# A change to a kernel

A Trainium2 kernel in raw Bass. Each change is traced through the code before it is run; then its result is given, and at the end why.

## The inputs

From the reference program:

~~~python
kernel_name = 'mk_vit_tower_d1_tok_img1024_r4_97afcf'
~~~

The reference program's inputs, by name, type and shape:

~~~text
x: float32 [16, 256, 256, 1]
L0_tok_Wa: float32 [1024, 1]
L0_tok_ba: float32 [1]
L0_tok_Wd1: float32 [3072, 3]
L0_tok_bd1: float32 [3]
L0_tok_Wd2: float32 [12288, 3]
L0_tok_bd2: float32 [3]
L0_tok_Wd3: float32 [49152, 3]
L0_tok_bd3: float32 [3]
L0_attn_W1: float32 [256, 768]
L0_attn_b1: float32 [768]
L0_attn_Wp: float32 [256, 256]
L0_attn_bp: float32 [256]
L0_ffn_Wp1: float32 [256, 128]
L0_ffn_bp1: float32 [128]
L0_ffn_Wp2: float32 [128, 8]
L0_ffn_bp2: float32 [8]
L0_ffn_W1: float32 [8, 256, 512]
L0_ffn_b1: float32 [8, 512]
L0_ffn_W2: float32 [8, 512, 256]
L0_ffn_b2: float32 [8, 256]
L0_ffn_Wo: float32 [256, 256]
L0_ffn_bo: float32 [256]
~~~

## The kernel

This version passes the check below. Parts that the changes do not touch are left out, as marked.

~~~python
from contextlib import ExitStack
import numpy as np
import concourse.bass as bass
from concourse import mybir
F32 = mybir.dt.float32
F32R = mybir.dt.float32r
BF16 = mybir.dt.bfloat16
U32 = mybir.dt.uint32
ALU = mybir.AluOpType
ACT = mybir.ActivationFunctionType
AX = mybir.AxisListType.X
P = 128
B, S, E = 16, 256, 256
H, D = 16, 16
NX, FF, NAV = 8, 512, 128
TT, CH, FT = S // P, E // P, FF // P
EPS = 1e-5
BLK = S // 8
IPT = P // BLK
TILES = B // IPT
UPI = 2
HU = H // UPI
UNITS = B * UPI
GH = 4
SLOTS = 6
KQ = SLOTS * D
KM = KQ + 2
RING = 4
BIG = -1.0e6
LVL = ((4, 128), (2, 64), (1, 32))
LW = [3 * r * c for r, c in LVL]
WD_OFF = [0, 3 * LW[0], 3 * (LW[0] + LW[1]), 3 * sum(LW)]
CONSTANTS = 12 + IPT
WD_W = 3 * sum(LW) + LVL[2][0] * LVL[2][1]
ARENA = 16960
WX_W = CH * FF + FT * E + FT + CH
def tower(nc, x, wd, bd, w1, bqk, bv, wp, bp, wp1, bp1, wp2, bp2, wx, wo, bo, out):
    bounce = nc.dram_tensor("bounce", [RING, 2, 3, P, S], BF16).ap()
    with ExitStack() as ctx:
        def sb(name, shape, dt=F32):
            return ctx.enter_context(nc.sbuf_tensor(name, shape, dt))
        def sem(name):
            return ctx.enter_context(nc.semaphore(name))
        S1 = ctx.enter_context(nc.psum_tensor("S1", [P, 1536], F32))
        S2 = ctx.enter_context(nc.psum_tensor("S2", [P, 1536], F32))
        PO = ctx.enter_context(nc.psum_tensor("PO", [P, 512], F32))
        PM = ctx.enter_context(nc.psum_tensor("PM", [P, 512], F32))
# ... lines 48 to 52 left out
        half = sb("half", [P, 2])
        stat = sb("stat", [P, 2, TT, 6])
        mv = sb("mv", [P, 2, TT, 2])
        ve = sb("ve", [P, 2, TT])
        rstd = sb("rstd", [P, 2, TT])
        xn = sb("xn", [P, 2, TT, E])
# ... lines 59 to 64 left out
        def sb(name, shape, dt=F32):
            return early.enter_context(nc.sbuf_tensor(name, shape, dt))
        QP = sb("QP", [P, RING, HU, S], BF16)
        KP = sb("KP", [P, RING, HU, S], BF16)
        arena = sb("arena", [P, ARENA])
        cur = [0]
        def carve(n):
            a = arena[:, cur[0]:cur[0] + n]
            cur[0] += n
            return a
# ... lines 75 to 82 left out
        QF = sb("QF", [P, 2, 2, S])
        QR = sb("QR", [P, 2, 2, S])
        QB = sb("QB", [P, 2, 2, 3, S], BF16)
        Va = sb("Va", [P, 2, TT, H, D, 2])
        PT = sb("PT", [P, 2, 1536])
        OS = sb("OS", [P, 2, 2, S])
        AU = sb("AU", [P, 2, S])
        SC = sb("SC", [P, 2, S])
        AC = sb("AC", [P, RING, S])
# ... lines 92 to 94 left out
        X = carve(8 * E)
        ALO = [flat4(QF)] + [carve(2 * r * c) for r, c in LVL[1:]]
        AHI = [flat4(QR)] + [carve(2 * r * c) for r, c in LVL[1:]]
        SLO = [AC[:, :, :].rearrange("p a b -> p (a b)")] + [carve(2 * r * c) for r, c in LVL[1:]]
        SHI = [flat4(OS)] + [carve(2 * r * c) for r, c in LVL[1:]]
        DT = [carve(n) for n in LW]
        GT = [carve(n) for n in LW]
        AA = [carve(r * c) for r, c in LVL]
        GA = [carve(r * c) for r, c in LVL]
        RX = carve(8 * E)
        WD = carve(WD_W)
# ... lines 106 to 117 left out
        def late(name, n, dt=F32R):
            return [ctx.enter_context(nc.sbuf_tensor(f"{name}{b}", [P, n], dt))[:, :] for b in range(2)]
        wH = late("wH", CH * FF + FT * E)
        wL = late("wL", CH * FF + FT * E)
        gH, gL = late("gH", FT * S), late("gL", FT * S)
        rH, rL = late("rH", CH * S), late("rL", CH * S)
# ... lines 124 to 126 left out
        FARENA = ARENA - 2 * (2 * FT * S + 2 * CH * S) - 2 * CH * E
        farena = ctx.enter_context(nc.sbuf_tensor("farena", [P, FARENA], F32))
        cur[0] = 0
        def carve(n):
            a = farena[:, cur[0]:cur[0] + n]
            cur[0] += n
            return a
        WX = [carve(WX_W) for _ in range(2)]
        WB = [carve(FT + CH) for _ in range(2)]
        gT = [carve(FT * S) for _ in range(2)]
        fin = [carve(TT * E) for _ in range(2)]
        wo_sb = carve(CH * E)
        bo3 = carve(E)
        wp1_sb = carve(CH * NAV)
        wp2_sb = carve(NX)
        bp1_sb = carve(1)
# ... lines 143 to 207 left out
        act_turn = sem("act_turn")
        sp_turn = sem("sp_turn")
        f_w = sem("f_w")
# ... lines 211 to 221 left out
        f_idr = sem("f_idr")
        f_wx1 = [sem(f"f_wx1{b}") for b in range(2)]
        f_wx2 = [sem(f"f_wx2{b}") for b in range(2)]
        f_rh = sem("f_rh")
        f_stat = sem("f_stat")
        f_rstd = sem("f_rstd")
        f_xn = sem("f_xn")
        f_base = sem("f_base")
        f_tr = sem("f_tr")
        f_xh = sem("f_xh")
        f_xt = sem("f_xt")
        f_wb = sem("f_wb")
# ... lines 234 to 237 left out
        f_ge = sem("f_ge")
        f_gh = sem("f_gh")
        f_wo = sem("f_wo")
        f_u = sem("f_u")
        f_g = sem("f_g")
        f_d = sem("f_d")
        f_r = sem("f_r")
        f_y = sem("f_y")
        f_fin = sem("f_fin")
        f_out = [sem(f"f_out{b}") for b in range(2)]
        def need(eng, s, v):
            if not isinstance(v, int) or v > 0:
                eng.wait_ge(s, v)
        def h_row(n, tt):
            return hN[:, bass.ds(n * TT + tt, 1), :].rearrange("p o e -> p (o e)")
        def bcast(ap, shape):
            return ap.to_broadcast(shape)
        FIRST, LAST = -3 * UPI, UNITS + 1
        LOOP0, LOOPS = 4, 5
        ROUTE0 = LOOP0 + 4 * LOOPS
        NR = B // 2
        def slots(eng, body, router):
            for u in range(FIRST + 3, LOOP0):
                body(u, u // 2, u, 0)
            with eng.Fori(0, LOOPS) as it:
                for k in range(4):
                    body(it * 4 + (LOOP0 + k), it * 2 + (LOOP0 + k) // 2, k, it + LOOP0 // RING)
            for u in range(ROUTE0, UNITS - 1):
                body(u, u // 2, u, 0)
                router(0, u - ROUTE0)
        def last_slot(body, u):
            body(u, u // 2, u, 0)
        def images(eng, body, count, done=0):
            turns = (B - 2) // 2
            for n in range(done, 2):
                body(n, n, 0)
            with eng.Fori(max(done // 2, 1), turns) as it:
                for b in range(2):
                    body(it * 2 + b, b, it)
            for n in range(turns * 2, count):
                body(n, n % 2, n // 2)
        def nothing(t):
            pass
        def tiles(eng, gates, synthesis, slot, split=nothing):
            def first(i):
                slot(FIRST + i, (FIRST + i) // 2, FIRST + i, 0)
# ... lines 284 to 296 left out
        def first_tile(t):
            return isinstance(t, int) and t == 0
        def last_tile(t):
            return isinstance(t, int) and t == TILES - 1
        fr, fc = LVL[0]
        VROWS = 5
# ... lines 303 to 306 left out
        def rows_out(eng, need_eng, t):
            need_eng(s_recd, t + 1)
            need_eng(s_recp, t + 1)
            for i in range(IPT):
                for tt in range(TT):
                    p0 = BLK * i + BLK // TT * tt
                    eng.dma_start(h_row(t * IPT + i, tt),
                                  RX[p0:p0 + BLK // TT, :].rearrange("p (r e) -> p r e", r=8)).then_inc(s_h0, 16)
        def columns_merged(eng, r0, r1):
            lo, hi = slo3[:, r0:r1, :], shi3[:, r0:r1, :]
            eng.tensor_tensor(rx3[:, r0:r1, 0::2], lo, hi, ALU.add)
            return eng.tensor_tensor(rx3[:, r0:r1, 1::2], lo, hi, ALU.subtract)
        def unit_ok(u):
            return not isinstance(u, int) or 0 <= u < UNITS
        def image_ok(n):
            return not isinstance(n, int) or 0 <= n < B
        def y_ps(b):
            return (S1 if b == 0 else S2)[:, 1024:1536]
        block = ctx.enter_context(nc.Block())
        @block.gpsimd
        def _(pool):
            pool.memset(ident[:, :], 0.0).then_inc(s_cst, 1)
            pool.memset(identb[:, :], 0.0).then_inc(s_cst, 1)
            pool.memset(maskb[:, :], 0.0).then_inc(s_cst, 1)
            pool.memset(blkones[:, :], 0.0).then_inc(s_cst, 1)
            pool.memset(half[:, :], -0.5).then_inc(s_cst, 1)
            for l in range(3):
                pool.memset(wscale[:, 3 * l:3 * l + 3], 0.25 ** (l + 1)).then_inc(s_cst, 1)
# ... lines 335 to 344 left out
            def slot(u, n, k, lap):
# ... lines 346 to 348 left out
                if unit_ok(w):
                    need(pool, s_hi, w + 1)
                    need(pool, s_lo, w - 1)
                    pool.tensor_tensor(QR[:, odd, :, :], QF[:, odd, :, :], QB[:, odd, :, 0, :],
                                       ALU.subtract).then_inc(s_r1, 1)
                if unit_ok(u):
                    select(u, 1)
# ... lines 356 to 368 left out
            def select(u, g):
                need(pool, s_exp, u * 2 + (g + 1))
                pool.sem_inc(s_turn, 1)
                pt = PT[:, g, :]
                for v in (pt[:, 0:1024].rearrange("p (h q) -> p h q", h=GH)[:, :, 0:P],
                          pt[:, 1024:1536].rearrange("p (h q) -> p h q", h=GH)):
                    pool.affine_select(out=v, in_=v, compare_op=ALU.is_ge, fill=0.0, base=0,
                                       pattern=[[0, GH], [1, P]], channel_multiplier=-1).then_inc(s_sel, 1)
            def high_columns(t):
                need(pool, s_x, (t + 1) * 16)
                pool.tensor_tensor(ahi3, x3[:, :, 0::2], x3[:, :, 1::2], ALU.subtract).then_inc(s_xfree, 1)
            def high_details(t):
                if not first_tile(t):
                    need(pool, s_gate, t * 10)
                need(pool, s_xfree, (t + 1) * 2)
                pool.tensor_tensor(d4[:, 1], ahi3[:, 0::2, :], ahi3[:, 1::2, :], ALU.add).then_inc(s_dhi, 1)
                pool.tensor_tensor(d4[:, 2], ahi3[:, 0::2, :], ahi3[:, 1::2, :], ALU.subtract).then_inc(s_dhi, 1)
            def tile_gates(t):
                need(pool, s_part, t * 4 + 1)
                need(pool, s_dhi, (t + 1) * 2)
                w0 = WD_OFF[0] + 2 * LW[0]
                pool.tensor_tensor(PT[:, 1, 0:LW[0]], DT[0], WD[:, w0:w0 + LW[0]], ALU.mult).then_inc(s_prod, 1)
# ... lines 391 to 413 left out
            def split_w1(t):
                pool.wait_ge(s_w1, 1)
                pool.tensor_tensor(w1L[:, :, :, :], w1_sb, w1H[:, :, :, :], ALU.subtract).then_inc(s_w1, 1)
            tiles(pool, tile_gates, tile_synthesis, slot, split_w1)
            def router(part_, step):
                if step == 1:
                    need(pool, f_lst, part_ + 1)
                    pool.tensor_tensor(lrstd[0:NR, :], lve[0:NR, :], half[0:NR, 0:1], ALU.pow).then_inc(f_lrs, 1)
            def split_1(n, b):
                need(pool, f_h1, n + 1)
                pool.tensor_tensor(wL[b][:, W1_], WX[b][:, W1_], wH[b][:, W1_], ALU.subtract).then_inc(f_l1, 1)
            def split_2(n, b):
                need(pool, f_h2, n + 1)
                pool.tensor_tensor(wL[b][:, W2_], WX[b][:, W2_], wH[b][:, W2_], ALU.subtract).then_inc(f_l2, 1)
            def deviation(n, b):
                need(pool, f_stat, n + 1)
                pool.tensor_tensor(rstd[:, b, :], ve[:, b, :], half[:, :], ALU.pow).then_inc(f_rstd, 1)
            def residual(n, b):
                need(pool, f_xn, (n + 1) * TT)
                for tt in range(TT):
                    a = h_row(n, tt)
                    pool.tensor_tensor(a, a, xn[:, b, tt, :], ALU.add).then_inc(f_base, 1)
            def ffn(n, b, m):
                if not isinstance(n, int) or n + 2 < B:
                    deviation(n + 2, b)
                split_2(n + 1, 1 - b)
                if not isinstance(n, int) or n + 2 < B:
                    split_1(n + 2, b)
                    residual(n + 2, b)
            slots(pool, slot, router)
            deviation(0, 0)
            split_1(0, 0)
            deviation(1, 1)
            last_slot(slot, UNITS - 1)
            split_2(0, 0)
            split_1(1, 1)
            residual(0, 0)
            residual(1, 1)
            ffn(0, 0, 0)
            deviation(3, 1)
            residual(3, 1)
            pool.wait_ge(f_base, 4 * TT)
            router(1, 1)
            pool.wait_ge(f_lrs, 2)
            split_2(2, 0)
# ... lines 459 to 463 left out
        def _(sp):
            def need_sp(s, v):
                need(sp, s, v)
                if not isinstance(v, int):
                    sp.sem_inc(sp_turn, 1)
            sp.dma_start(X, x[0]).then_inc(s_x, 16)
            for part_, c0, c1 in ((s_wdc, WD_OFF[1], WD_W), (s_wd, 0, WD_OFF[1])):
                for i in range(IPT):
                    sp.dma_start(WD[BLK * i:BLK * i + BLK, c0:c1], wd[:, c0:c1]).then_inc(part_, 16)
            sp.dma_start(bdt, bcast(bd, [P, 10])).then_inc(s_wd, 16)
            sp.wait_ge(s_xfree, 2)
            sp.dma_start(X, x[1]).then_inc(s_x, 16)
            sp.dma_start(w1_sb, w1).then_inc(s_wts, 16)
            sp.dma_start(wp_sb[:, :, :], wp).then_inc(s_wts, 16)
            sp.dma_start(bqk_sb[:, :, :], bqk).then_inc(s_wts, 16)
            sp.dma_start(bv_sb[:, :], bcast(bv, [P, E])).then_inc(s_wts, 16)
            sp.dma_start(bp_sb[:, :], bcast(bp, [P, E])).then_inc(s_wts, 16)
            def tile(t):
                if not first_tile(t) and not last_tile(t):
                    need_sp(s_xfree, (t + 1) * 2)
                    src = x[t + 1] if isinstance(t, int) else x[bass.ds(t + 1, 1)].rearrange("o p c -> (o p) c")
                    sp.dma_start(X, src).then_inc(s_x, 16)
            def slot(u, n, k, lap):
                v, w = u + 1, u + 3
# ... lines 488 to 493 left out
                if unit_ok(w):
# ... lines 495 to 497 left out
                    for o, dst, plan in ((0, QP, ((0, 0, 3, 3), (3, 0, 2, 2), (5, 0, 1, 1))),
                                         (1, KP, ((0, 0, 1, 3), (3, 1, 1, 2), (5, 2, 1, 1)))):
                        for at, part0, parts, count in plan:
                            src = bounce[r, o, part0:part0 + parts].rearrange("s (d h) t -> (s d) (h t)", h=HU)
                            if parts < count:
                                src = bounce[r, o, part0:part0 + 1].rearrange(
                                    "s (d h) t -> s d (h t)", h=HU).to_broadcast([count, D, HU * S])
                            sp.dma_start(dst[at * D:(at + count) * D, r, :, :], src).then_inc(s_qp[r], 16)
                if isinstance(u, int) and u == -1:
                    rows_out(sp, need_sp, TILES - 1)
# ... lines 508 to 514 left out
            def router(part_, step):
                if step == 0:
                    if part_ == 0:
                        sp.wait_ge(s_h0, 16 * B * TT)
                        sp.dma_start(wo_sb, wo).then_inc(f_w, 16)
                        sp.dma_start(bo3, bcast(bo, [P, E])).then_inc(f_w, 16)
                        sp.dma_start(wp1_sb, wp1).then_inc(f_w, 16)
                        sp.dma_start(wp2_sb, wp2).then_inc(f_w, 16)
                        sp.dma_start(bp1_sb, bp1).then_inc(f_w, 16)
                        sp.dma_start(bp2_sb[0:NR, :], bcast(bp2, [NR, NX])).then_inc(f_w, 16)
                    sp.wait_ge(s_h2, (part_ + 1) * NR)
                    i0 = part_ * NR * TT
                    sp.dma_start(lastr[0:NR, :], hN[P - 1:P, i0 + 1:i0 + NR * TT:TT, :]).then_inc(f_last, 16)
                if step == 5:
                    sp.wait_ge(f_idx, part_ + 1)
                    sp.dma_start(idxr[:, part_ * NR:(part_ + 1) * NR], idx8[:, part_, 0:1]).then_inc(f_idr, 16)
                    sp.wait_ge(f_idr, 16 * (part_ + 1))
                    if part_ == 0:
                        for n in range(2):
                            load_expert(n, n)
            def load_expert(n, b):
                e = sp.value_load(idxr[0:1, bass.ds(n, 1)], min_val=0, max_val=NX - 1)
                src = wx[bass.ds(e, 1)].rearrange("o p c -> (o p) c")
                need_sp(f_l1, n - 1)
                sp.dma_start(WX[b][:, W1_], src[:, W1_]).then_inc(f_wx1[b], 16)
                need_sp(f_l2, n - 1)
                need_sp(f_wb, n - 1)
                sp.dma_start(WX[b][:, CH * FF:WX_W], src[:, CH * FF:WX_W]).then_inc(f_wx2[b], 16)
            def store(n, b):
                need_sp(f_fin, (n + 1) * TT)
                sp.dma_start(out[bass.ds(n, 1)].rearrange("o (t p) e -> p (o t) e", p=P),
                             fin[b].rearrange("p (t e) -> p t e", t=TT)).then_inc(f_out[b], 16)
            def ffn(n, b, m):
                if not isinstance(n, int) or n > 0:
                    store(n - 1, 1 - b)
                if not isinstance(n, int) or n + 3 < B:
                    load_expert(n + 3, 1 - b)
# ... lines 552 to 571 left out
        def _(act):
            def need_act(s, v):
                need(act, s, v)
                act.sem_inc(act_turn, 1)
            dt3, gt3 = ([m[l].rearrange("p (k n) -> p k n", k=3) for l in range(3)] for m in (DT, GT))
            def tile_gates(t):
                need(act, s_prod, t + 1)
                nc.scalar.activation(PT[:, 1, 0:LW[0]], PT[:, 1, 0:LW[0]], ACT.Copy, scale=0.5,
                                     accum_out=part[:, 2:3]).then_inc(s_psum, 1)
# ... lines 581 to 629 left out
            def exponential(u, g):
                need(act, s_p2, u * 2 + (g + 1))
                need(act, s_pv, u * 2 + (g - 1))
                nc.scalar.activation(PT[:, g, :], S2[:, :], ACT.Exp, scale=float(D) ** -0.5).then_inc(s_exp, 1)
            def split_w1(t):
                nc.scalar.copy(w1H[:, :, :, :], w1_sb).then_inc(s_w1, 1)
            tiles(act, tile_gates, tile_synthesis, slot, split_w1)
            def router(part_, step):
                if step == 3:
                    need(act, f_ga, part_ + 1)
                    nc.scalar.activation(gact[:, 0:NR], PM[:, 0:NR], ACT.Gelu, bias=bp1_sb).then_inc(f_gae, 1)
            slots(act, slot, router)
            def ffn_xh(n, b):
                need(act, f_tr, n + 1)
                need(act, f_u, (n - 1) * 2)
                nc.scalar.copy(xH[b], PM[:, :]).then_inc(f_xh, 1)
            def split_1(n, b, m):
                act.wait_ge(f_wx1[b], (m + 1) * 16)
                need(act, f_u, (n - 1) * 2)
                nc.scalar.copy(wH[b][:, W1_], WX[b][:, W1_]).then_inc(f_h1, 1)
            def split_2(n, b, m):
                act.wait_ge(f_wx2[b], (m + 1) * 16)
                need(act, f_d, n - 1)
                nc.scalar.copy(wH[b][:, W2_], WX[b][:, W2_]).then_inc(f_h2, 1)
            def biases(n, b, m):
                act.wait_ge(f_wx2[b], (m + 1) * 16)
                need(act, f_r, (n - 1) * CH)
                nc.scalar.copy(WB[b], WX[b][:, CH * FF + FT * E:WX_W]).then_inc(f_wb, 1)
            def ffn_rh(n, b):
                need(act, f_d, n + 1)
                need(act, f_y, n - 1)
                for c in range(CH):
                    nc.scalar.activation(rH[b][:, c * S:(c + 1) * S], PO[:, c * S:(c + 1) * S], ACT.Identity,
                                         bias=WB[b][:, FT + c:FT + c + 1]).then_inc(f_rh, 1)
            def ffn_gelu(n, b):
                for j in range(2):
                    need(act, f_u, n * 2 + (j + 1))
                    need(act, f_wb, n + 1)
                    need(act, f_g, (n - 1) * 2)
                    for c in range(2):
                        f = 2 * j + c
                        src = (S1 if b == 0 else S2)[:, f * S:(f + 1) * S]
                        ins = nc.scalar.activation(gT[b][:, f * S:(f + 1) * S], src, ACT.Gelu, bias=WB[b][:, f:f + 1])
                        ins.then_inc(f_ge, 1)
                    half_ = slice(2 * j * S, 2 * (j + 1) * S)
                    need(act, f_d, n - 1)
                    need(act, f_ge, n * 4 + 2 * (j + 1))
                    nc.scalar.copy(gH[b][:, half_], gT[b][:, half_]).then_inc(f_gh, 1)
            def ffn(n, b, m):
                ffn_xh(n + 1, 1 - b)
                split_2(n + 1, 1 - b, m + b)
                ffn_rh(n, b)
                if not isinstance(n, int) or n + 2 < B:
                    split_1(n + 2, b, m + 1)
                ffn_gelu(n + 1, 1 - b)
                if not isinstance(n, int) or n + 2 < B:
                    biases(n + 2, b, m + 1)
            split_1(0, 0, 0)
            split_2(0, 0, 0)
            biases(0, 0, 0)
            act.wait_ge(s_d, UNITS)
            act.wait_ge(s_v, B)
            ffn_xh(0, 0)
            last_slot(slot, UNITS - 1)
            biases(1, 1, 0)
            for n in range(3):
                ffn(n, n % 2, n // 2)
            router(1, 3)
            ffn(3, 1, 1)
            images(act, ffn, B - 1, done=4)
            ffn_rh(B - 1, 1)
        @block.vector
        def _(dve):
            tt_ = dve.tensor_tensor
# ... lines 704 to 729 left out
            def low_columns(t):
                need(dve, s_x, (t + 1) * 16)
                tt_(alo3, x3[:, :, 0::2], x3[:, :, 1::2], ALU.add).then_inc(s_xfree, 1)
            def low_details(t):
                dve.drain()
                if not first_tile(t):
                    need(dve, s_gate, t * 10)
                tt_(AA[0].rearrange("p (r c) -> p r c", r=fr), alo3[:, 0::2, :], alo3[:, 1::2, :], ALU.add)
                tt_(d4[:, 0], alo3[:, 0::2, :], alo3[:, 1::2, :], ALU.subtract)
                dve.drain()
                dve.sem_inc(s_part, 1)
# ... lines 741 to 807 left out
            def ln_stat(n, b, done):
                for tt in range(TT):
                    dve.bn_stats(stat[:, b, tt, :], h_row(n, tt))
                dve.drain()
                for tt in range(TT):
                    dve.bn_aggr(mv[:, b, tt, :], stat[:, b, tt, :])
                dve.drain()
                dve.tensor_scalar(ve[:, b, :], mv[:, b, :, 1], EPS, None, ALU.add).then_inc(done, 1)
            def ln_apply(n, b, rs, free, freed, done):
                need(dve, rs, n + 1)
                need(dve, free, freed)
                for tt in range(TT):
                    dve.tensor_scalar(xn[:, b, tt, :], h_row(n, tt), mv[:, b, tt, 0:1], rstd[:, b, tt:tt + 1],
                                      ALU.subtract, ALU.mult).then_inc(done, 1)
# ... lines 822 to 859 left out
            def normalise(u, n, k):
                need(dve, s_oc[k % 2], n * 32)
                dve.reciprocal(SC[:, k % 2, :], SC[:, k % 2, :])
                dve.drain()
                if k % 2 == 0 and image_ok(n + 2):
                    low_part(u, n, k)
                need(dve, s_wp, n - 1)
                tt_(AC[:, (k - 2) % RING, :], AU[:, k % 2, :], SC[:, k % 2, :], ALU.mult).then_inc(s_ac, 1)
            def low_part(u, n, k):
                need(dve, s_xh, n + 3)
                need(dve, s_v, n + 1)
                need(dve, s_d, u + 2)
                b = (k // 2 + 2) % 2
                tt_(xTL[:, b, :, :].rearrange("p c t -> p (c t)"), PM[:, :],
                    xTH[:, b, :, :].rearrange("p c t -> p (c t)"), ALU.subtract).then_inc(s_xt, 1)
            def join(n):
                need(dve, s_wp, n + 1)
                need(dve, s_bp, (n + 1) * TT)
                a = hN[:, bass.ds(n * TT, TT), :]
                tt_(a, a, PM[:, :].rearrange("p (t e) -> p t e", t=TT), ALU.add).then_inc(s_h2, 1)
            def row_max(v, kv, g):
                b = kv % 2
                need(dve, s_p1, v * 2 + (g + 1))
                need(dve, s_mt, v - 1)
                m = mx[:, b, :].rearrange("p (h t) -> p h t", t=TT)[:, GH * g:GH * (g + 1), :]
                dve.tensor_reduce(m[:, :, 1],
                                  S1[:, 0:1024].rearrange("p (h q) -> p h q", h=GH), AX, ALU.max).then_inc(s_mx, 1)
                dve.tensor_reduce(m[:, :, 0],
                                  S1[:, 1024:1536].rearrange("p (h q) -> p h q", h=GH), AX, ALU.max).then_inc(s_mx, 1)
            tiles(dve, tile_gates, tile_synthesis, slot)
            def router(part_, step):
                lr = lastr[0:NR, :]
                if step == 1:
                    dve.wait_ge(f_last, 16 * (part_ + 1))
                    if part_ == 0:
                        dve.wait_ge(f_w, 16 * 6)
                        dve.tensor_scalar(bo3, bo3, 0.3, None, ALU.mult)
                    dve.bn_stats(lstat[0:NR, :], lr)
                    dve.drain()
                    dve.bn_aggr(lmv[0:NR, :], lstat[0:NR, :])
                    dve.drain()
                    dve.tensor_scalar(lve[0:NR, :], lmv[0:NR, 1:2], EPS, None, ALU.add).then_inc(f_lst, 1)
                    dve.wait_ge(f_lrs, part_ + 1)
                    dve.tensor_scalar(lr, lr, lmv[0:NR, 0:1], lrstd[0:NR, :], ALU.subtract, ALU.mult).then_inc(f_ln, 1)
                if step == 2:
                    dve.wait_ge(f_lt, part_ + 1)
                    dve.tensor_copy(lastT[:, 0:CH * NR], PM[:, 0:CH * NR]).then_inc(f_lte, 1)
                if step == 4:
                    dve.wait_ge(f_lg, part_ + 1)
                    tt_(logit[0:NR, :], PM[0:NR, 0:NX], bp2_sb[0:NR, :], ALU.add).then_inc(f_lge, 1)
                    dve.drain()
                    dve.max(top8[0:NR, :], logit[0:NR, :])
                    dve.drain()
                    dve.max_index(idx8[:, part_, :], top8[0:NR, :], logit[0:NR, :]).then_inc(f_idx, 1)
                    dve.drain()
            def ffn_in(n, b):
                ln_stat(n, b, f_stat)
                need(dve, f_base, (n - 1) * TT)
                ln_apply(n, b, f_rstd, f_tr, n - 1, f_xn)
            def ffn_xt(n, b):
                need(dve, f_xh, n + 1)
                need(dve, f_u, (n - 1) * 2)
                tt_(xL[b], PM[:, :], xH[b], ALU.subtract).then_inc(f_xt, 1)
            def ffn_gl(n, b):
                need(dve, f_d, n - 1)
                for j in range(2):
                    half_ = slice(2 * j * S, 2 * (j + 1) * S)
                    need(dve, f_gh, n * 2 + (j + 1))
                    tt_(gL[b][:, half_], gT[b][:, half_], gH[b][:, half_], ALU.subtract).then_inc(f_g, 1)
            def ffn_rl(n, b):
                need(dve, f_rh, (n + 1) * CH)
                need(dve, f_y, n - 1)
                for c in range(CH):
                    dve.scalar_tensor_tensor(out=rL[b][:, c * S:(c + 1) * S], in0=PO[:, c * S:(c + 1) * S],
                                             scalar=WB[b][:, FT + c:FT + c + 1], in1=rH[b][:, c * S:(c + 1) * S],
                                             op0=ALU.add, op1=ALU.subtract).then_inc(f_r, 1)
            def ffn_base(n, b, m):
                need(dve, f_base, (n + 1) * TT)
                need(dve, f_out[b], m * 16)
                for tt in range(TT):
                    tt_(fin[b][:, tt * E:(tt + 1) * E], h_row(n, tt), bo3, ALU.add)
                dve.drain()
            def ffn_fin(n, b):
                need(dve, f_y, n + 1)
                for tt in range(TT):
                    f = fin[b][:, tt * E:(tt + 1) * E]
                    dve.scalar_tensor_tensor(out=f, in0=y_ps(b)[:, tt * E:(tt + 1) * E], scalar=0.3, in1=f,
                                             op0=ALU.mult, op1=ALU.add).then_inc(f_fin, 1)
            def ffn(n, b, m):
                ffn_xt(n + 1, 1 - b)
                if not isinstance(n, int) or n + 2 < B:
                    ffn_in(n + 2, b)
                ffn_rl(n, b)
                ffn_base(n, b, m)
                ffn_gl(n + 1, 1 - b)
                ffn_fin(n, b)
            slots(dve, slot, router)
            ffn_in(0, 0)
            dve.wait_ge(s_d, UNITS)
# ... lines 959 to 962 left out
            dve.drain()
            tt_(woL, wo_sb, woH, ALU.subtract).then_inc(f_wo, 1)
            last_slot(slot, UNITS - 1)
            last_slot(slot, UNITS)
            ffn_xt(1, 1)
            ffn_in(2, 0)
            normalise(UNITS + 1, B, UNITS + 1)
            ffn_rl(0, 0)
            ffn_base(0, 0, 0)
            ffn_gl(1, 1)
            ffn_fin(0, 0)
            join(B - 1)
            ffn_xt(2, 0)
            ffn_in(3, 1)
            router(1, 1)
            ffn_rl(1, 1)
            ffn_base(1, 1, 0)
            ffn_gl(2, 0)
            ffn_fin(1, 1)
            router(1, 2)
            for n in range(2, 4):
                ffn(n, n % 2, n // 2)
            router(1, 4)
            images(dve, ffn, B - 1, done=4)
            ffn_rl(B - 1, 1)
            ffn_base(B - 1, 1, B // 2 - 1)
            ffn_fin(B - 1, 1)
        @block.tensor
        def _(pe):
            mm = pe.matmul
            def three(out_, w_parts, x_parts, pick_w, pick_x, start, stop):
                (wh, wl), (xh, xl) = w_parts, x_parts
                mm(out_, pick_w(wh), pick_x(xh), start=start, stop=False)
                mm(out_, pick_w(wh), pick_x(xl), start=False, stop=False)
                return mm(out_, pick_w(wl), pick_x(xh), start=False, stop=stop)
            pe.wait_ge(s_cst, CONSTANTS)
            def tile(t):
                if last_tile(t):
                    pe.wait_ge(s_qa, 2)
                need(pe, s_part, (t + 1) * 4)
                need(pe, s_psum, t + 1)
                mm(PM[:, 0:10], blkones[:, :], part, start=True, stop=True).then_inc(s_zps, 1)
            def scores_max(v, kv, lap, g):
                r = kv % RING
# ... lines 1007 to 1129 left out
            def router(part_, step):
                if step == 2:
                    pe.wait_ge(f_ln, part_ + 1)
                    settle(part_, step)
                    for c in range(CH):
                        ins = pe.transpose(PM[:, c * NR:(c + 1) * NR], lastr[0:NR, c * P:(c + 1) * P], ident[0:NR, 0:NR])
                    ins.then_inc(f_lt, 1)
                if step == 3:
                    settle(part_, step)
                    pe.wait_ge(f_lte, part_ + 1)
                    for c in range(CH):
                        ins = mm(PM[:, 0:NR], wp1_sb[:, c * NAV:(c + 1) * NAV], lastT[:, c * NR:(c + 1) * NR],
                                 start=(c == 0), stop=(c == CH - 1))
                    ins.then_inc(f_ga, 1)
                if step == 4:
                    settle(part_, step)
                    pe.wait_ge(f_gae, part_ + 1)
                    mm(PM[0:NR, 0:NX], gact[:, 0:NR], wp2_sb, start=True, stop=True).then_inc(f_lg, 1)
            def settle(part_, step):
                if part_ == 0:
                    u = ROUTE0 + step
                    need(pe, s_qa, 2 * min(u + 5, UNITS))
                    need(pe, s_ms, min(u + 2, UNITS))
                    need(pe, s_va, min(u // 2 + 2, B))
                    need(pe, s_h2, min((u - 1) // 2, B))
                else:
                    pe.wait_ge(f_xt, step + 1)
            def ffn_tr(n, b):
                need(pe, f_xn, (n + 1) * TT)
                need(pe, f_xt, n)
                for c in range(CH):
                    for tt in range(TT):
                        ins = pe.transpose(PM[:, c * S + tt * P:c * S + (tt + 1) * P], xn[:, b, tt, c * P:(c + 1) * P],
                                           ident[:, :])
                ins.then_inc(f_tr, 1)
            def ffn_up(n, b, m):
                need(pe, f_xt, n + 1)
                need(pe, f_l1, n + 1)
                need(pe, f_ge, (n - 1) * FT)
                for f in range(FT):
                    for c in range(CH):
                        w0 = c * FF + f * P
                        ins = three((S1 if b == 0 else S2)[:, f * S:(f + 1) * S], (wH[b], wL[b]), (xH[b], xL[b]),
                                    lambda w: w[:, w0:w0 + P], lambda x_: x_[:, c * S:(c + 1) * S],
                                    start=(c == 0), stop=(c == CH - 1))
                    if f % 2:
                        ins.then_inc(f_u, 1)
            def ffn_down(n, b):
                need(pe, f_l2, n + 1)
                need(pe, f_r, n * CH)
                for c in range(CH):
                    for f in range(FT):
                        if c == 0 and f % 2 == 0:
                            need(pe, f_g, n * 2 + (f // 2 + 1))
                        w0 = CH * FF + f * E + c * P
                        ins = three(PO[:, c * S:(c + 1) * S], (wH[b], wL[b]), (gH[b], gL[b]),
                                    lambda w: w[:, w0:w0 + P], lambda g_: g_[:, f * S:(f + 1) * S],
                                    start=(f == 0), stop=(f == FT - 1))
                ins.then_inc(f_d, 1)
            def ffn_y(n, b):
                need(pe, f_r, (n + 1) * CH)
                need(pe, f_fin, (n - 1) * TT)
                for tt in range(TT):
                    for c in range(CH):
                        t0 = c * S + tt * P
                        ins = three(y_ps(b)[:, tt * E:(tt + 1) * E], (rH[b], rL[b]), (woH, woL),
                                    lambda r_: r_[:, t0:t0 + P], lambda w: w[:, c * E:(c + 1) * E],
                                    start=(c == 0), stop=(c == CH - 1))
                ins.then_inc(f_y, 1)
            def ffn(n, b, m):
                ffn_tr(n + 1, 1 - b)
                ffn_down(n, b)
                ffn_up(n + 1, 1 - b, m + b)
                ffn_y(n, b)
# ... lines 1204 to 1251 left out
def kernel(**inputs):
    import concourse.bacc as bacc
    from concourse.bass_utils import run_bass_kernel_spmd
    nc = bacc.Bacc("TRN2", target_bir_lowering=False, num_devices=1)
    arrays = layouts({k: np.asarray(v) for k, v in inputs.items()})
    args = {k: nc.dram_tensor(f"in_{k}", v.shape, mybir.dt.from_np(v.dtype), kind="ExternalInput").ap()
            for k, v in arrays.items()}
    args["out"] = nc.dram_tensor("out_h", (B, S, E), F32, kind="ExternalOutput").ap()
    tower(nc, **args)
    r = run_bass_kernel_spmd(nc, [{f"in_{k}": v for k, v in arrays.items()}], core_ids=[0])
    return r.results[0]["out_h"]
~~~

## The check

Each version is built for the chip and then run in the instruction-level simulator with its race detector on. The run must end, and the outputs must be finite and agree with the reference within bounds. A version can fail by a data race, a semaphore race, a deadlock, NaN or inf, wrong values, a read of memory that it has not written, or a refusal by the build. The simulator fills memory that was never written with NaN and refuses most reads of bytes that still belong to an earlier tile.

## Change 1, to the kernel above

~~~diff
--- before.py
+++ after.py
@@ -133,10 +133,15 @@
             return a
         WX = [carve(WX_W) for _ in range(2)]
         WB = [carve(FT + CH) for _ in range(2)]
-        gT = [carve(FT * S) for _ in range(2)]
         fin = [carve(TT * E) for _ in range(2)]
         wo_sb = carve(CH * E)
-        bo3 = carve(E)
+        bo_b = carve(E)
+        bo_s = carve(E)
+        bo_r = carve(P).bitcast(BF16)
+        bo_k = carve(P).bitcast(BF16)
+        ones_k = carve(P // 2).bitcast(BF16)
+        fneg = [carve(TT) for _ in range(2)]
+        fone = [carve(TT) for _ in range(2)]
         wp1_sb = carve(CH * NAV)
         wp2_sb = carve(NX)
         bp1_sb = carve(1)
@@ -222,7 +227,7 @@
         f_idr = sem("f_idr")
         f_wx1 = [sem(f"f_wx1{b}") for b in range(2)]
         f_wx2 = [sem(f"f_wx2{b}") for b in range(2)]
-        f_rh = sem("f_rh")
+        f_dev = sem("f_dev")
         f_stat = sem("f_stat")
         f_rstd = sem("f_rstd")
         f_xn = sem("f_xn")
@@ -322,6 +327,8 @@
             return not isinstance(n, int) or 0 <= n < B
         def y_ps(b):
             return (S1 if b == 0 else S2)[:, 1024:1536]
+        def g_ps(b, cols):
+            return (S1 if b == 0 else S2)[:, cols]
         block = ctx.enter_context(nc.Block())
         @block.gpsimd
         def _(pool):
@@ -427,19 +434,17 @@
                 pool.tensor_tensor(wL[b][:, W2_], WX[b][:, W2_], wH[b][:, W2_], ALU.subtract).then_inc(f_l2, 1)
             def deviation(n, b):
                 need(pool, f_stat, n + 1)
-                pool.tensor_tensor(rstd[:, b, :], ve[:, b, :], half[:, :], ALU.pow).then_inc(f_rstd, 1)
-            def residual(n, b):
-                need(pool, f_xn, (n + 1) * TT)
-                for tt in range(TT):
-                    a = h_row(n, tt)
-                    pool.tensor_tensor(a, a, xn[:, b, tt, :], ALU.add).then_inc(f_base, 1)
+                need(pool, f_base, (n - 1) * TT)
+                pool.tensor_tensor(rstd[:, b, :], ve[:, b, :], half[:, :], ALU.pow).then_inc(f_dev, 1)
+                need(pool, f_dev, n + 1)
+                pool.scalar_tensor_tensor(out=fneg[b], in0=mv[:, b, :, 0], scalar=-1.0, in1=rstd[:, b, :],
+                                          op0=ALU.mult, op1=ALU.mult).then_inc(f_rstd, 1)
+                pool.tensor_scalar(fone[b], rstd[:, b, :], 1.0, None, ALU.add).then_inc(f_rstd, 1)
             def ffn(n, b, m):
+                split_2(n + 1, 1 - b)
                 if not isinstance(n, int) or n + 2 < B:
                     deviation(n + 2, b)
-                split_2(n + 1, 1 - b)
-                if not isinstance(n, int) or n + 2 < B:
                     split_1(n + 2, b)
-                    residual(n + 2, b)
             slots(pool, slot, router)
             deviation(0, 0)
             split_1(0, 0)
@@ -447,12 +452,8 @@
             last_slot(slot, UNITS - 1)
             split_2(0, 0)
             split_1(1, 1)
-            residual(0, 0)
-            residual(1, 1)
             ffn(0, 0, 0)
             deviation(3, 1)
-            residual(3, 1)
-            pool.wait_ge(f_base, 4 * TT)
             router(1, 1)
             pool.wait_ge(f_lrs, 2)
             split_2(2, 0)
@@ -517,7 +518,7 @@
                     if part_ == 0:
                         sp.wait_ge(s_h0, 16 * B * TT)
                         sp.dma_start(wo_sb, wo).then_inc(f_w, 16)
-                        sp.dma_start(bo3, bcast(bo, [P, E])).then_inc(f_w, 16)
+                        sp.dma_start(bo_b, bcast(bo, [P, E])).then_inc(f_w, 16)
                         sp.dma_start(wp1_sb, wp1).then_inc(f_w, 16)
                         sp.dma_start(wp2_sb, wp2).then_inc(f_w, 16)
                         sp.dma_start(bp1_sb, bp1).then_inc(f_w, 16)
@@ -655,41 +656,47 @@
                 act.wait_ge(f_wx2[b], (m + 1) * 16)
                 need(act, f_r, (n - 1) * CH)
                 nc.scalar.copy(WB[b], WX[b][:, CH * FF + FT * E:WX_W]).then_inc(f_wb, 1)
-            def ffn_rh(n, b):
-                need(act, f_d, n + 1)
-                need(act, f_y, n - 1)
-                for c in range(CH):
-                    nc.scalar.activation(rH[b][:, c * S:(c + 1) * S], PO[:, c * S:(c + 1) * S], ACT.Identity,
-                                         bias=WB[b][:, FT + c:FT + c + 1]).then_inc(f_rh, 1)
+            def ffn_xn(n, b):
+                need(act, f_rstd, (n + 1) * 2)
+                need(act, f_tr, n - 1)
+                for tt in range(TT):
+                    nc.scalar.activation(xn[:, b, tt, :], h_row(n, tt), ACT.Identity, bias=fneg[b][:, tt:tt + 1],
+                                         scale=rstd[:, b, tt:tt + 1]).then_inc(f_xn, 1)
+            def ffn_base(n, b):
+                for tt in range(TT):
+                    nc.scalar.activation(h_row(n, tt), h_row(n, tt), ACT.Identity, bias=fneg[b][:, tt:tt + 1],
+                                         scale=fone[b][:, tt:tt + 1]).then_inc(f_base, 1)
             def ffn_gelu(n, b):
                 for j in range(2):
                     need(act, f_u, n * 2 + (j + 1))
                     need(act, f_wb, n + 1)
-                    need(act, f_g, (n - 1) * 2)
                     for c in range(2):
                         f = 2 * j + c
-                        src = (S1 if b == 0 else S2)[:, f * S:(f + 1) * S]
-                        ins = nc.scalar.activation(gT[b][:, f * S:(f + 1) * S], src, ACT.Gelu, bias=WB[b][:, f:f + 1])
-                        ins.then_inc(f_ge, 1)
+                        src = g_ps(b, slice(f * S, (f + 1) * S))
+                        nc.scalar.activation(src, src, ACT.Gelu, bias=WB[b][:, f:f + 1]).then_inc(f_ge, 1)
                     half_ = slice(2 * j * S, 2 * (j + 1) * S)
                     need(act, f_d, n - 1)
                     need(act, f_ge, n * 4 + 2 * (j + 1))
-                    nc.scalar.copy(gH[b][:, half_], gT[b][:, half_]).then_inc(f_gh, 1)
+                    nc.scalar.copy(gH[b][:, half_], g_ps(b, half_)).then_inc(f_gh, 1)
             def ffn(n, b, m):
                 ffn_xh(n + 1, 1 - b)
                 split_2(n + 1, 1 - b, m + b)
-                ffn_rh(n, b)
-                if not isinstance(n, int) or n + 2 < B:
-                    split_1(n + 2, b, m + 1)
                 ffn_gelu(n + 1, 1 - b)
                 if not isinstance(n, int) or n + 2 < B:
+                    ffn_xn(n + 2, b)
+                    split_1(n + 2, b, m + 1)
+                    ffn_base(n + 2, b)
                     biases(n + 2, b, m + 1)
             split_1(0, 0, 0)
             split_2(0, 0, 0)
             biases(0, 0, 0)
+            ffn_xn(0, 0)
+            ffn_base(0, 0)
             act.wait_ge(s_d, UNITS)
             act.wait_ge(s_v, B)
             ffn_xh(0, 0)
+            ffn_xn(1, 1)
+            ffn_base(1, 1)
             last_slot(slot, UNITS - 1)
             biases(1, 1, 0)
             for n in range(3):
@@ -697,7 +704,6 @@
             router(1, 3)
             ffn(3, 1, 1)
             images(act, ffn, B - 1, done=4)
-            ffn_rh(B - 1, 1)
         @block.vector
         def _(dve):
             tt_ = dve.tensor_tensor
@@ -893,7 +899,17 @@
                     dve.wait_ge(f_last, 16 * (part_ + 1))
                     if part_ == 0:
                         dve.wait_ge(f_w, 16 * 6)
-                        dve.tensor_scalar(bo3, bo3, 0.3, None, ALU.mult)
+                        dve.memset(ones_k, 1.0)
+                        dve.memset(bo_k, 0.0)
+                        dve.tensor_copy(bo_r, bo_b)
+                        dve.drain()
+                        dve.tensor_copy(bo_k[0:1, :], bo_r[0:1, :])
+                        tt_(bo_s, bo_b, bo_r, ALU.subtract)
+                        dve.drain()
+                        dve.tensor_copy(bo_r, bo_s)
+                        dve.drain()
+                        dve.tensor_copy(bo_k[32:33, :], bo_r[32:33, :])
+                        tt_(bo_k[64:65, :], bo_s[64:65, :], bo_r[64:65, :], ALU.subtract)
                     dve.bn_stats(lstat[0:NR, :], lr)
                     dve.drain()
                     dve.bn_aggr(lmv[0:NR, :], lstat[0:NR, :])
@@ -913,9 +929,8 @@
                     dve.max_index(idx8[:, part_, :], top8[0:NR, :], logit[0:NR, :]).then_inc(f_idx, 1)
                     dve.drain()
             def ffn_in(n, b):
+                need(dve, f_rstd, (n - 1) * 2)
                 ln_stat(n, b, f_stat)
-                need(dve, f_base, (n - 1) * TT)
-                ln_apply(n, b, f_rstd, f_tr, n - 1, f_xn)
             def ffn_xt(n, b):
                 need(dve, f_xh, n + 1)
                 need(dve, f_u, (n - 1) * 2)
@@ -925,34 +940,34 @@
                 for j in range(2):
                     half_ = slice(2 * j * S, 2 * (j + 1) * S)
                     need(dve, f_gh, n * 2 + (j + 1))
-                    tt_(gL[b][:, half_], gT[b][:, half_], gH[b][:, half_], ALU.subtract).then_inc(f_g, 1)
+                    tt_(gL[b][:, half_], g_ps(b, half_), gH[b][:, half_], ALU.subtract).then_inc(f_g, 1)
             def ffn_rl(n, b):
-                need(dve, f_rh, (n + 1) * CH)
+                need(dve, f_d, n + 1)
+                need(dve, f_wb, n + 1)
                 need(dve, f_y, n - 1)
+                for c in range(CH):
+                    dve.tensor_scalar(rH[b][:, c * S:(c + 1) * S], PO[:, c * S:(c + 1) * S],
+                                      WB[b][:, FT + c:FT + c + 1], None, ALU.add)
+                dve.drain()
                 for c in range(CH):
                     dve.scalar_tensor_tensor(out=rL[b][:, c * S:(c + 1) * S], in0=PO[:, c * S:(c + 1) * S],
                                              scalar=WB[b][:, FT + c:FT + c + 1], in1=rH[b][:, c * S:(c + 1) * S],
                                              op0=ALU.add, op1=ALU.subtract).then_inc(f_r, 1)
-            def ffn_base(n, b, m):
+            def ffn_fin(n, b, m):
+                need(dve, f_y, n + 1)
                 need(dve, f_base, (n + 1) * TT)
                 need(dve, f_out[b], m * 16)
                 for tt in range(TT):
-                    tt_(fin[b][:, tt * E:(tt + 1) * E], h_row(n, tt), bo3, ALU.add)
-                dve.drain()
-            def ffn_fin(n, b):
-                need(dve, f_y, n + 1)
-                for tt in range(TT):
                     f = fin[b][:, tt * E:(tt + 1) * E]
-                    dve.scalar_tensor_tensor(out=f, in0=y_ps(b)[:, tt * E:(tt + 1) * E], scalar=0.3, in1=f,
+                    dve.scalar_tensor_tensor(out=f, in0=y_ps(b)[:, tt * E:(tt + 1) * E], scalar=0.3, in1=h_row(n, tt),
                                              op0=ALU.mult, op1=ALU.add).then_inc(f_fin, 1)
             def ffn(n, b, m):
                 ffn_xt(n + 1, 1 - b)
                 if not isinstance(n, int) or n + 2 < B:
                     ffn_in(n + 2, b)
                 ffn_rl(n, b)
-                ffn_base(n, b, m)
                 ffn_gl(n + 1, 1 - b)
-                ffn_fin(n, b)
+                ffn_fin(n, b, m)
             slots(dve, slot, router)
             ffn_in(0, 0)
             dve.wait_ge(s_d, UNITS)
@@ -968,25 +983,22 @@
             ffn_in(2, 0)
             normalise(UNITS + 1, B, UNITS + 1)
             ffn_rl(0, 0)
-            ffn_base(0, 0, 0)
             ffn_gl(1, 1)
-            ffn_fin(0, 0)
+            ffn_fin(0, 0, 0)
             join(B - 1)
             ffn_xt(2, 0)
             ffn_in(3, 1)
             router(1, 1)
             ffn_rl(1, 1)
-            ffn_base(1, 1, 0)
             ffn_gl(2, 0)
-            ffn_fin(1, 1)
+            ffn_fin(1, 1, 0)
             router(1, 2)
             for n in range(2, 4):
                 ffn(n, n % 2, n // 2)
             router(1, 4)
             images(dve, ffn, B - 1, done=4)
             ffn_rl(B - 1, 1)
-            ffn_base(B - 1, 1, B // 2 - 1)
-            ffn_fin(B - 1, 1)
+            ffn_fin(B - 1, 1, B // 2 - 1)
         @block.tensor
         def _(pe):
             mm = pe.matmul
@@ -1165,7 +1177,7 @@
             def ffn_up(n, b, m):
                 need(pe, f_xt, n + 1)
                 need(pe, f_l1, n + 1)
-                need(pe, f_ge, (n - 1) * FT)
+                need(pe, f_g, (n - 1) * 2)
                 for f in range(FT):
                     for c in range(CH):
                         w0 = c * FF + f * P
@@ -1190,11 +1202,12 @@
                 need(pe, f_r, (n + 1) * CH)
                 need(pe, f_fin, (n - 1) * TT)
                 for tt in range(TT):
+                    mm(y_ps(b)[:, tt * E:(tt + 1) * E], ones_k[0:96, :], bo_k[0:96, :], start=True, stop=False)
                     for c in range(CH):
                         t0 = c * S + tt * P
                         ins = three(y_ps(b)[:, tt * E:(tt + 1) * E], (rH[b], rL[b]), (woH, woL),
                                     lambda r_: r_[:, t0:t0 + P], lambda w: w[:, c * E:(c + 1) * E],
-                                    start=(c == 0), stop=(c == CH - 1))
+                                    start=False, stop=(c == CH - 1))
                 ins.then_inc(f_y, 1)
             def ffn(n, b, m):
                 ffn_tr(n + 1, 1 - b)
~~~

### Trace

1. Hunks in order.
- `farena`: `gT` goes (2048 words). `bo_s`, `bo_r`, `bo_k`, `ones_k`, `fneg`, `fone` come (256+128+128+64+4+4 = 584 words), and `bo3` becomes `bo_b`.
- Semaphores: `f_rh` goes, `f_dev` comes. `g_ps` names columns of S1/S2.
- Pool: `deviation` now makes `rstd`, `fneg`, `fone`, with `f_rstd` +2 per image. `residual` and a `f_base` wait go, and `split_2` moves ahead of `deviation`.
- SP: the bias row lands in `bo_b`.
- ACT: `ffn_rh` goes. `ffn_xn` and `ffn_base` come, and Gelu runs in place in PSUM.
- DVE: router step 1 builds a three-part bf16 bias. `ffn_in` loses `ln_apply`, `ffn_gl` reads PSUM, `ffn_rl` also makes `rH`, and `ffn_fin` absorbs the base.
- PE: `ffn_up` waits on `f_g`, and `ffn_y` opens with a bf16 bias matmul.

2. Shapes and overlay. `carve(P).bitcast(BF16)` is 256 bf16 and `carve(P // 2)` is 128, matching N=256 and M=128. The arena need falls by 1464 words, so space closes. `wo_sb` and later pieces shift down over old `WD` bytes. Who still uses those? The printed early carves include X, detail, gate, RX and WD buffers. SP waits `s_h0, 16 * B * TT` and `s_h2` before loading; DVE waits `f_w` for six loads before touching `bo_*`; Pool passes router step 1 behind `f_lst` before writing `fneg`. The early users are behind these waits.

3. Is the algebra right? `xn = rstd*h - mean*rstd`, with `fneg = (mean * -1) * rstd`. `ffn_base` gives `(1+rstd)*h - mean*rstd = h + xn`, the old residual. The output is `0.3*(y+bo) + h + xn`, where before it was `0.3*y + (h+xn+0.3*bo)`. These are equal.

4. Bias split. `memset(bo_k, 0.0)`, `bo_r = bf16(bo)`, drain. Row 0 gets the high part and `bo_s = bo_b - bo_r`; drain. `bo_r = bf16(bo_s)`; drain. Row 32 gets the middle and row 64 gets `bo_s - bo_r`. Each producer has a drain before its consumer, and `bo_r` is overwritten only after both readers drained. Start partitions 0, 32 and 64 match within each two-input op. Rows 0..95 are all written, since the memset covers the rest with zero, so ones times rows sums the three parts. PE reads them behind `f_r`, incremented by later DVE work after further drains.

5. Accumulation group in `ffn_y`. The bias matmul has `start=True` on `tt*E:(tt+1)*E`, then six with `start=False`. At tt=1 the start clears the written bits of the whole bank (the Trainium skill, PSUM page). Does that damage tt=0? Its group has ended and the data stay, so no.

6. Gelu in PSUM. FT*S = 1024 columns, banks 0 and 1 of S1/S2; `y_ps` is bank 2. For j=0 PE finishes f=0,1 (bank 0), then increments `f_u`. ACT runs two Gelus there while PE fills bank 1. ACT waits `f_ge` at `n*4+2`, copies into `gH`, and increments `f_gh`. DVE then waits `n*2+1` and reads bank 0 while ACT is in bank 1. The 4-byte fp32 write to PSUM is legal. No two engines share a bank.

7. Reuse of those banks. `ffn_up(2,0)` waits `f_g >= 2`, both halves of image 0; a middle n=8 waits 14, images 0..6; n=15 waits 28. The ACT copy precedes through `f_gh`. The removed ACT wait on `f_g` protected `gT`; now `f_u` implies PE passed its own `f_g` wait.

8. `f_rstd` counts. Pool adds 2 per image; ACT waits 2, 4, ..., 32. `ffn_in(2)` waits 2, so Pool has finished `mv`/`ve` of image 0 before DVE rewrites slot 0. `deviation(2)` waits `f_base >= 2`, so ACT has finished the scalars of image 0. Pool's own reads of `rstd` follow `f_dev >= n+1`, which covers the cross-instruction hazard. The `mv` values are drained before the `ve` increment of `f_stat`.

9. Writers of `xn` and `h`. ACT `ffn_xn(n)` waits `f_tr >= n-1`, so image n-2 is transposed. `ffn_base` rewrites `h_row` after DVE statistics through `f_stat`, Pool, `f_rstd`. For image 0 the attention users of `xn` lie in left-out slot lines; Pool's `deviation(0,0)` comes after `slots`, as before. Could `ffn_base` spoil router input? Rows 0..7 go to `lastr` before ACT's router(0,3) through `f_ga`. For rows 8..15, `base(8)` is in `ffn(6)`, after router(1,3). Closed.

10. `rH` now from DVE. It waits `f_d`, `f_wb`, `f_y n-1`, writes, drains, then `rL` increments `f_r`. PE's `ffn_y` waits `(n+1)*CH`, covering both. `ffn_down` waits `n*CH`, after all PO readers. `biases(n)` waits `f_r (n-1)*CH`, after the last reader of WB; ACT's own Gelu reader is earlier. PO is one input with `rH` from SBUF, so only one tensor comes from PSUM.

11. Deadlock, prologue. DVE `ffn_in(0,0)` gives `f_stat` 1, Pool gives `f_rstd` 2, ACT `ffn_xn(0,0)` gives `f_xn` 2, PE transposes, then `ffn_xh(0,0)`. ACT next needs `f_rstd` 4, from `deviation(1,1)`, which Pool issues before its last slot. That needs `f_stat` 2 from left-out DVE lines; Pool already stood at this same wait before its last slot. Pool `ffn(0)`: `split_2(1)`, `deviation(2)` with `f_stat` 3 and `f_base` 2, then `deviation(3)` with `f_base` 4; ACT supplies 4 before its last slot.

12. Deadlock, steady trip n=6. ACT: `xh(7)`, `split_2(7)`, `gelu(7)`, `xn(8)`. `gelu(7)` needs `up(7)`, which follows `down(6)`, needing `f_g` 14 from DVE's previous trip. `xn(8)` needs `deviation(8)`, after `split_2(7)`, whose `f_h2` ACT already gave; DVE gives `f_stat` 9 after `xt(7)`. `tr(8)` belongs to the next trip. No cycle. In the last trip, n=14, the guarded parts are skipped and `gelu(15)` runs; `ffn_fin(15)` needs `f_base` 32, supplied in `ffn(13)`.

13. PM and part 1 of the router. `settle` waits `f_xt`; whatever holds `ffn_tr` behind the router's PM readers is in left-out PE lines. `f_xn` was incremented before those reads by the old DVE order too, so moving it to ACT removes no order there.

14. `ffn_fin`: `f_out[b]` at `m*16` still guards `fin`, and `h_row` is read behind `f_base`.

15. Nothing found fails. The riskiest new access is DVE reading Gelu results in S1/S2 before PE refills them, closed by `need(pe, f_g, (n - 1) * 2)`. What remains open is left-out slot code and Pool's `scalar_tensor_tensor`, on whose legality there the Trainium skill does not say. The forecast is a pass.

Verdict before the run: it passes the check (chance of passing: 80 in 100).

### Result

The version was refused by the build.

~~~text
ValueError: I-505: Engine Pool is invalid for TensorScalarPtr instruction. Must be DVE. A scalar_tensor_tensor runs only on the Vector engine (DVE), and the compiler refuses the program. Use nc.vector.scalar_tensor_tensor
  line 1273, in kernel: tower(nc, **args)
  line 333, in tower: @block.gpsimd
  line 449, in _: deviation(0, 0)
  line 440, in deviation: pool.scalar_tensor_tensor(out=fneg[b], in0=mv[:, b, :, 0], scalar=-1.0, in1=rstd[:, b, :],
~~~

## Trying a fix

The build refuses the program while Pool's block is traced. The call `deviation(0, 0)`, line 449 of `kernel`'s trace, reaches line 440, `pool.scalar_tensor_tensor(out=fneg[b], ...)`. The message calls it a TensorScalarPtr instruction that is invalid on Pool and must be on DVE. Change 1 added that line; step 15 left its legality open and yet forecast a pass. No other printed Pool line uses the form; the `scalar_tensor_tensor` calls in `ffn_rl` and `ffn_fin` are on DVE. A repair can make `-mean * rstd` from legal Pool instructions. Moving it to DVE would put a wait for `rstd` back into DVE's order. A product followed by a negation stays on Pool, but the negation reads the product, so it needs a second `f_dev` count: two per image, waited at `n * 2 + 1` and `n * 2 + 2`.

~~~diff
--- before.py
+++ after.py
@@ -437,8 +437,9 @@
                 need(pool, f_base, (n - 1) * TT)
                 pool.tensor_tensor(rstd[:, b, :], ve[:, b, :], half[:, :], ALU.pow).then_inc(f_dev, 1)
-                need(pool, f_dev, n + 1)
-                pool.scalar_tensor_tensor(out=fneg[b], in0=mv[:, b, :, 0], scalar=-1.0, in1=rstd[:, b, :],
-                                          op0=ALU.mult, op1=ALU.mult).then_inc(f_rstd, 1)
+                need(pool, f_dev, n * 2 + 1)
+                pool.tensor_tensor(fneg[b], mv[:, b, :, 0], rstd[:, b, :], ALU.mult).then_inc(f_dev, 1)
                 pool.tensor_scalar(fone[b], rstd[:, b, :], 1.0, None, ALU.add).then_inc(f_rstd, 1)
+                need(pool, f_dev, n * 2 + 2)
+                pool.tensor_scalar(fneg[b], fneg[b], -1.0, None, ALU.mult).then_inc(f_rstd, 1)
             def ffn(n, b, m):
                 split_2(n + 1, 1 - b)
~~~

Pool then issues only `tensor_tensor` and immediate `tensor_scalar` here, and negating a rounded product gives the same value. `f_rstd` still rises by 2 per image, so the waits on ACT and DVE stand, and `f_dev` is waited only by Pool. No space is added. The risks are that Pool also refuses `tensor_scalar`, which the untouched `fone` line uses too, and that the refusal hid a later build error or a race in the rest of change 1. Chance of passing: 68 in 100.

The patched version passed the check.

The pass confirms that Pool may issue `tensor_tensor` and immediate `tensor_scalar` here, and that the doubled `f_dev` counts hold; the patched version was not run on a chip. The patch cures the fault. It gives up the fused operation for one more Pool instruction and, because in the patch the negation reads the product, one more wait. No hunk of change 1 was tested alone.

## Why change 1 failed

The deciding rule comes from the message: `scalar_tensor_tensor` runs only on the Vector engine, and the build applies the rule before any wait or value matters. Before the change, Pool's `deviation` issued only a `tensor_tensor` with `ALU.pow`, and DVE's `ln_apply` did the subtraction and the multiplication, so the rule was kept.

On a chip. The build refuses this version, so no program exists and nothing reaches a chip.

The trace in hindsight. Step 15 went wrong. It named the legality of Pool's `scalar_tensor_tensor` as open and then forecast a pass. Step 8 had already worked through the semaphores around this instruction without asking whether Pool may run it at all.

The printed code gave a warning, though no proof. In the kernel before the change, each printed `scalar_tensor_tensor` is issued through `dve`, in `ffn_rl` and `ffn_fin`, while the printed Pool arithmetic is `tensor_tensor`, beside `memset` and `affine_select`. The diff therefore put this form on an engine where nothing printed had used it.

Step 2 also misread an order: in SP's `router` the wait on `s_h0` comes before the six loads, but the wait on `s_h2` comes after them, before the `lastr` load. So `s_h2` does not guard those six loads. This has no part in the refusal, and the patched version passes with that order unchanged.

These counts hold on recount: 2048 minus 584 is 1464 words, `f_rstd` is 2 per image before and after the patch, `ffn_up` waits 2, 14 and 28 for n = 2, 8 and 15, and `down(6)` needs `f_g` 14.

To carry over. When a change moves arithmetic to another engine as a fused `scalar_tensor_tensor`, check that the engine accepts that instruction before tracing its semaphores; here the build accepts it only on the Vector engine, while a separate `tensor_scalar` and `tensor_tensor` on Pool build.
